# Moving the expert output bias and last expert's sum into the closing PE step, and reshaping the handover from half products to full products

A Trainium2 kernel in raw Bass, reviewed for correctness before it was run.

## The reference

~~~python
import numpy as np
import jax
import jax.numpy as jnp
def _softmax(x, axis=-1):
    return jax.nn.softmax(x, axis=axis)
def _gelu(x):
    return jax.nn.gelu(x, approximate=True)
def _silu(x):
    return jax.nn.silu(x)
def _sigmoid(x):
    return jax.nn.sigmoid(x)
def _layernorm(x, axis=-1, eps=1e-05):
    m = jnp.mean(x, axis=axis, keepdims=True)
    v = jnp.var(x, axis=axis, keepdims=True)
    return (x - m) / jnp.sqrt(v + eps)
def _scatter_add(tgt, idx, src, axis=0):
    return tgt.at[idx].add(src)
def _segment_sum(src, seg, n):
    return jax.ops.segment_sum(src, seg, n)
kernel_name = 'mk_xattn_ffn_d2_seqx_r8_d4ed20'
def setup_inputs(seed: int=0):
    np.random.seed(seed)
    _w = jnp.asarray
    def _rec_inputs():
        import jax
        import jax.numpy as jnp
        _rk = jax.random.key(seed)
        x = 7.22e-05 + 1 * jax.random.normal(jax.random.fold_in(_rk, 1), (2, 512, 128), jnp.float32)
        _lenS = 512 - jax.random.randint(jax.random.fold_in(_rk, 7), (2,), 0, max(1, 512 // 4) + 1, jnp.int32)
        _lenS2 = 32 - jax.random.randint(jax.random.fold_in(_rk, 8), (2,), 0, max(1, 32 // 4) + 1, jnp.int32)
        _ctx_768P = jax.random.normal(jax.random.fold_in(_rk, 11), (2, 16, 96), jnp.float32)
        _ctx_768c = jax.random.dirichlet(jax.random.fold_in(_rk, 511), 0.3 * jnp.ones((16,), jnp.float32), (2, 32))
        _ctx_768t = jnp.einsum('bsk,bkd->bsd', _ctx_768c, _ctx_768P)
        _ctx_768t = _ctx_768t * jax.lax.rsqrt(jnp.mean(jnp.square(_ctx_768t)) + 1e-12) * 0.953939
        ctx_768 = -0.000191848 + 0.999787 * (_ctx_768t + 0.3 * jax.random.normal(jax.random.fold_in(_rk, 611), (2, 32, 96), jnp.float32))
        return (x, ctx_768)
    x, ctx_768 = _rec_inputs()
    def _L0_xattn_setup():
        import jax, jax.numpy as jnp
        import numpy as np
        B, LQ, LK = (4, 256, 256)
        D1, D2, H = (128, 96, 128)
        key = jax.random.key(seed)
        ks = jax.random.split(key, 9)
        s1, s2, sh = (1.0 / np.sqrt(D1), 1.0 / np.sqrt(D2), 1.0 / np.sqrt(H))
        return {'query': jax.random.normal(ks[0], (B, LQ, D1), jnp.float32), 'key': jax.random.normal(ks[1], (B, LK, D2), jnp.float32), 'value': jax.random.normal(ks[2], (B, LK, D2), jnp.float32), 'Wq': jax.random.normal(ks[3], (D1, H), jnp.float32) * s1, 'bq': jax.random.normal(ks[4], (H,), jnp.float32) * s1, 'Wk': jax.random.normal(ks[5], (D2, H), jnp.float32) * s2, 'bk': jax.random.normal(ks[6], (H,), jnp.float32) * s2, 'Wv': jax.random.normal(ks[7], (D2, H), jnp.float32) * s2, 'bv': jax.random.normal(ks[8], (H,), jnp.float32) * s2}
    _L0_xattn_all = _L0_xattn_setup()
    _L0_xattn_in = {k: v for k, v in _L0_xattn_all.items() if k in ('Wq', 'bq', 'Wk', 'bk', 'Wv', 'bv')}
    del _L0_xattn_all
    def _L0_ffn_setup():
        import jax, jax.numpy as jnp
        import numpy as np
        from jax import lax
        T, B, I, M, O = (32, 64, 128, 128, 128)
        def _xavier(key, shape):
            fan_out, fan_in = shape
            limit = float(np.sqrt(6.0 / (fan_in + fan_out)))
            return jax.random.uniform(key, shape, jnp.float32, -limit, limit)
        key = jax.random.key(seed)
        ks = jax.random.split(key, 9)
        x = jax.random.normal(ks[0], (T, B, I), jnp.float32)
        return {'x': x, 'wf': _xavier(ks[1], (M, I)), 'uf': _xavier(ks[2], (M, M)), 'bf': jnp.zeros((M,), jnp.float32), 'wi': _xavier(ks[3], (M, I)), 'ui': _xavier(ks[4], (M, M)), 'bi': jnp.zeros((M,), jnp.float32), 'wc': _xavier(ks[5], (M, I)), 'uc': _xavier(ks[6], (M, M)), 'bc': jnp.zeros((M,), jnp.float32), 'wo': _xavier(ks[7], (O, I)), 'uo': _xavier(ks[8], (O, M)), 'bo': jnp.zeros((O,), jnp.float32), 'in_c': jnp.zeros((M,), jnp.float32)}
    _L0_ffn_all = _L0_ffn_setup()
    _L0_ffn_in = {k: v for k, v in _L0_ffn_all.items() if k in ('wf', 'uf', 'bf', 'wi', 'ui', 'bi', 'wc', 'uc', 'bc', 'wo', 'uo', 'bo', 'in_c')}
    del _L0_ffn_all
    def _L1_xattn_setup():
        import jax, jax.numpy as jnp
        import numpy as np
        HEADS = 16
        DIM_HEAD = 64
        QUERY_DIM = 128
        CONTEXT_DIM = 96
        INNER = HEADS * DIM_HEAD
        SCALE = DIM_HEAD ** (-0.5)
        key = jax.random.key(seed)
        ks = jax.random.split(key, 7)
        B, Sq, Skv = (4, 256, 256)
        x = jax.random.normal(ks[0], (B, Sq, QUERY_DIM), dtype=jnp.float32)
        context = jax.random.normal(ks[1], (B, Skv, CONTEXT_DIM), dtype=jnp.float32)
        w_q = jax.random.normal(ks[2], (QUERY_DIM, INNER), dtype=jnp.float32) / np.sqrt(QUERY_DIM)
        w_k = jax.random.normal(ks[3], (CONTEXT_DIM, INNER), dtype=jnp.float32) / np.sqrt(CONTEXT_DIM)
        w_v = jax.random.normal(ks[4], (CONTEXT_DIM, INNER), dtype=jnp.float32) / np.sqrt(CONTEXT_DIM)
        w_o = jax.random.normal(ks[5], (INNER, QUERY_DIM), dtype=jnp.float32) / np.sqrt(INNER)
        b_o = jax.random.normal(ks[6], (QUERY_DIM,), dtype=jnp.float32) * 0.02
        return {'x': x, 'context': context, 'w_q': w_q, 'w_k': w_k, 'w_v': w_v, 'w_o': w_o, 'b_o': b_o}
    _L1_xattn_all = _L1_xattn_setup()
    _L1_xattn_in = {k: v for k, v in _L1_xattn_all.items() if k in ('w_q', 'w_k', 'w_v', 'w_o', 'b_o')}
    del _L1_xattn_all
    def _L1_ffn_setup():
        import jax, jax.numpy as jnp
        import numpy as np
        D_MODEL = 128
        N_EXPERTS = 8
        TOP_K = 2
        FFN_HIDDEN = 4 * D_MODEL
        key = jax.random.key(seed)
        ks = jax.random.split(key, 6)
        def xavier(k, shape):
            fan_in, fan_out = (shape[-2], shape[-1])
            lim = jnp.sqrt(6.0 / (fan_in + fan_out))
            return jax.random.uniform(k, shape, jnp.float32, -lim, lim)
        x = jax.random.normal(ks[0], (4, 256, D_MODEL), jnp.float32)
        w_gate = xavier(ks[1], (N_EXPERTS, D_MODEL))
        W1 = xavier(ks[2], (N_EXPERTS, D_MODEL, FFN_HIDDEN))
        b1 = jnp.zeros((N_EXPERTS, FFN_HIDDEN), jnp.float32)
        W2 = xavier(ks[3], (N_EXPERTS, FFN_HIDDEN, D_MODEL))
        b2 = jnp.zeros((N_EXPERTS, D_MODEL), jnp.float32)
        return {'x': x, 'w_gate': w_gate, 'W1': W1, 'b1': b1, 'W2': W2, 'b2': b2}
    _L1_ffn_all = _L1_ffn_setup()
    _L1_ffn_in = {k: v for k, v in _L1_ffn_all.items() if k in ('w_gate', 'W1', 'b1', 'W2', 'b2')}
    del _L1_ffn_all
    return {'x': x, 'ctx_768': ctx_768, 'L0_xattn_Wq': _L0_xattn_in['Wq'], 'L0_xattn_bq': _L0_xattn_in['bq'], 'L0_xattn_Wk': _L0_xattn_in['Wk'], 'L0_xattn_bk': _L0_xattn_in['bk'], 'L0_xattn_Wv': _L0_xattn_in['Wv'], 'L0_xattn_bv': _L0_xattn_in['bv'], 'L0_ffn_wf': _L0_ffn_in['wf'], 'L0_ffn_uf': _L0_ffn_in['uf'], 'L0_ffn_bf': _L0_ffn_in['bf'], 'L0_ffn_wi': _L0_ffn_in['wi'], 'L0_ffn_ui': _L0_ffn_in['ui'], 'L0_ffn_bi': _L0_ffn_in['bi'], 'L0_ffn_wc': _L0_ffn_in['wc'], 'L0_ffn_uc': _L0_ffn_in['uc'], 'L0_ffn_bc': _L0_ffn_in['bc'], 'L0_ffn_wo': _L0_ffn_in['wo'], 'L0_ffn_uo': _L0_ffn_in['uo'], 'L0_ffn_bo': _L0_ffn_in['bo'], 'L0_ffn_in_c': _L0_ffn_in['in_c'], 'L1_xattn_w_q': _L1_xattn_in['w_q'], 'L1_xattn_w_k': _L1_xattn_in['w_k'], 'L1_xattn_w_v': _L1_xattn_in['w_v'], 'L1_xattn_w_o': _L1_xattn_in['w_o'], 'L1_xattn_b_o': _L1_xattn_in['b_o'], 'L1_ffn_w_gate': _L1_ffn_in['w_gate'], 'L1_ffn_W1': _L1_ffn_in['W1'], 'L1_ffn_b1': _L1_ffn_in['b1'], 'L1_ffn_W2': _L1_ffn_in['W2'], 'L1_ffn_b2': _L1_ffn_in['b2']}
def reference(x, ctx_768, L0_xattn_Wq, L0_xattn_bq, L0_xattn_Wk, L0_xattn_bk, L0_xattn_Wv, L0_xattn_bv, L0_ffn_wf, L0_ffn_uf, L0_ffn_bf, L0_ffn_wi, L0_ffn_ui, L0_ffn_bi, L0_ffn_wc, L0_ffn_uc, L0_ffn_bc, L0_ffn_wo, L0_ffn_uo, L0_ffn_bo, L0_ffn_in_c, L1_xattn_w_q, L1_xattn_w_k, L1_xattn_w_v, L1_xattn_w_o, L1_xattn_b_o, L1_ffn_w_gate, L1_ffn_W1, L1_ffn_b1, L1_ffn_W2, L1_ffn_b2):
    import jax
    import jax.numpy as jnp
    def _L0_xattn_ref(query, key, value, Wq, bq, Wk, bk, Wv, bv):
        import jax, jax.numpy as jnp
        import numpy as np
        B, LQ, LK = (4, 256, 256)
        D1, D2, H = (128, 96, 128)
        q = jnp.einsum('bqd,dh->bqh', query, Wq) + bq
        k = jnp.einsum('bkd,dh->bkh', key, Wk) + bk
        v = jnp.einsum('bkd,dh->bkh', value, Wv) + bv
        scores = jnp.einsum('bqh,bkh->bqk', q, k)
        weights = jax.nn.softmax(scores, axis=-1)
        return jnp.einsum('bqk,bkh->bqh', weights, v)
    def _L0_ffn_ref(x, wf, uf, bf, wi, ui, bi, wc, uc, bc, wo, uo, bo, in_c):
        import jax, jax.numpy as jnp
        import numpy as np
        from jax import lax
        T, B, I, M, O = (32, 64, 128, 128, 128)
        def _xavier(key, shape):
            fan_out, fan_in = shape
            limit = float(np.sqrt(6.0 / (fan_in + fan_out)))
            return jax.random.uniform(key, shape, jnp.float32, -limit, limit)
        batch = x.shape[1]
        c0 = jnp.broadcast_to(in_c, (batch, in_c.shape[0]))
        def step(c, xt):
            ft = jax.nn.sigmoid(xt @ wf.T + c @ uf.T + bf)
            it = jax.nn.sigmoid(xt @ wi.T + c @ ui.T + bi)
            gt = jnp.tanh(xt @ wc.T + c @ uc.T + bc)
            c = ft * c + it * gt
            return (c, None)
        c_final, _ = lax.scan(step, c0, x)
        h = jnp.tanh(jnp.einsum('tbi,oi->tbo', x, wo) + c_final @ uo.T + bo)
        return h
    def _L1_xattn_ref(x, context, w_q, w_k, w_v, w_o, b_o):
        import jax, jax.numpy as jnp
        import numpy as np
        HEADS = 16
        DIM_HEAD = 64
        QUERY_DIM = 128
        CONTEXT_DIM = 96
        INNER = HEADS * DIM_HEAD
        SCALE = DIM_HEAD ** (-0.5)
        B, Sq, _ = x.shape
        Skv = context.shape[1]
        q = (x @ w_q).reshape(B, Sq, HEADS, DIM_HEAD).transpose(0, 2, 1, 3)
        k = (context @ w_k).reshape(B, Skv, HEADS, DIM_HEAD).transpose(0, 2, 1, 3)
        v = (context @ w_v).reshape(B, Skv, HEADS, DIM_HEAD).transpose(0, 2, 1, 3)
        sim = jnp.einsum('bhid,bhjd->bhij', q, k) * SCALE
        attn = jax.nn.softmax(sim, axis=-1)
        out = jnp.einsum('bhij,bhjd->bhid', attn, v)
        out = out.transpose(0, 2, 1, 3).reshape(B, Sq, INNER)
        return out @ w_o + b_o
    def _L1_ffn_ref(x, w_gate, W1, b1, W2, b2):
        import jax, jax.numpy as jnp
        import numpy as np
        D_MODEL = 128
        N_EXPERTS = 8
        TOP_K = 2
        FFN_HIDDEN = 4 * D_MODEL
        B, S, D = x.shape
        flat_x = x.reshape(-1, D)
        gate = jax.nn.softmax(flat_x @ w_gate.T, axis=-1)
        topk_scores, topk_idx = jax.lax.top_k(gate, TOP_K)
        cw = (jax.nn.one_hot(topk_idx, N_EXPERTS, dtype=flat_x.dtype) * topk_scores[..., None]).sum(axis=1)
        h = jax.nn.gelu(jnp.einsum('td,edh->teh', flat_x, W1) + b1, approximate=False)
        y = jnp.einsum('teh,ehd->ted', h, W2) + b2
        out = jnp.einsum('ted,te->td', y, cw)
        return out.reshape(B, S, D)
    x = x + _L0_xattn_ref(_layernorm(x, axis=-1), ctx_768, ctx_768, L0_xattn_Wq, L0_xattn_bq, L0_xattn_Wk, L0_xattn_bk, L0_xattn_Wv, L0_xattn_bv)
    x = x + _L0_ffn_ref(_layernorm(x, axis=-1), L0_ffn_wf, L0_ffn_uf, L0_ffn_bf, L0_ffn_wi, L0_ffn_ui, L0_ffn_bi, L0_ffn_wc, L0_ffn_uc, L0_ffn_bc, L0_ffn_wo, L0_ffn_uo, L0_ffn_bo, L0_ffn_in_c)
    x = x + _L1_xattn_ref(_layernorm(x, axis=-1), ctx_768, L1_xattn_w_q, L1_xattn_w_k, L1_xattn_w_v, L1_xattn_w_o, L1_xattn_b_o)
    x = x + _L1_ffn_ref(_layernorm(x, axis=-1), L1_ffn_w_gate, L1_ffn_W1, L1_ffn_b1, L1_ffn_W2, L1_ffn_b2)
    return x
_drawn_inputs = setup_inputs
def setup_inputs(seed=0):
    import zlib
    import numpy as np
    out = dict(_drawn_inputs(seed))
    spreads = {'L0_ffn_bf': (0.0, 0.8),
     'L0_ffn_bi': (0.0, 0.758),
     'L0_ffn_bc': (0.0, 0.434),
     'L0_ffn_bo': (0.0, 0.1),
     'L0_ffn_in_c': (0.0, 0.428),
     'L1_ffn_b1': (0.0, 0.32),
     'L1_ffn_b2': (0.0, 0.1)}
    factors = {'L0_xattn_bk': 8.0, 'L0_ffn_uf': 4.889, 'L0_ffn_ui': 3.04, 'L1_xattn_b_o': 3.823}
    for name, (base, spread) in spreads.items():
        noise = np.random.default_rng([zlib.crc32(name.encode()), seed]).standard_normal(out[name].shape)
        drawn = base * np.exp(spread * noise) if base else spread * noise
        out[name] = jnp.asarray(drawn.astype(out[name].dtype))
    for name, factor in factors.items():
        out[name] = (out[name] * factor).astype(out[name].dtype)
    return out
~~~

## The kernel before

This version passed the check below.

Parts that the change does not touch are left out, as marked.

~~~python
from contextlib import ExitStack
import concourse.bass as bass
from concourse import mybir
F32 = mybir.dt.float32
F32R = mybir.dt.float32r
ALU = mybir.AluOpType
ACT = mybir.ActivationFunctionType
X = mybir.AxisListType.X
P = 128
B = 2
S = 512
T = S // P
D = 128
C = 96
J = 32
H = 16
DH = 64
HC = H * DH // P
KC = H * J // P
HPC = P // J
E = 8
F = 512
FC = F // P
LAG = 2
PAIR = 2 * FC
EPS = 1e-5
LOWEST = -3e38
WARM_UP = 8
PACK0 = [("ctxT", B * J), ("wq0", D), ("wk0", D), ("wv0", D), ("centre", D), ("bq0", 1)]
PACK1 = [("ident", P), ("bandmask", T), ("descend", E), ("minus_half", T), ("euler", T * E), ("bias_f", 4),
         ("in_c", 1), ("wgT", E), ("b1", E * FC)]
ROUTER0, TURN1, ROUTER1, TURN_COMBINE, OUTPUT_BIAS = 1, 3, 5, 12, 14
XH1 = 4
SHIFT0, X_LO1, SHIFT1, COMBINE_T, ACC = 2, 4, 6, 13, 14
def two_layers(nc, i, out):
    ctx = ExitStack()
    with ctx:
        def sb(name, shape, dt=F32):
            return ctx.enter_context(nc.sbuf_tensor(name, shape, dt))
        def sem(name):
            return ctx.enter_context(nc.semaphore(name))
        psum = ctx.enter_context(nc.psum_tensor("psum", [P, 8, 512], F32))
        def bank(n):
            return psum[:, n, :]
        def overlay(name, shapes, whole):
            words = whole[1]
            for d in whole[2:]:
                words *= d
            space, at, views = sb(name, [P, words]), 0, []
            for shape in [whole, *shapes]:
                n = 1
                for d in shape[1:]:
                    n *= d
                start = 0 if shape is whole else at
                at = at if shape is whole else at + n
                assert at <= words
                names = " ".join("abcd"[:len(shape) - 1])
# ... lines 58 to 60 left out
        def packed(name, parts):
            space, at, views = sb(name, [P, sum(n for _, n in parts)]), 0, {}
            for part, n in parts:
                views[part] = space[:, at:at + n]
                at += n
            return space, views
# ... lines 67 to 76 left out
        setup1, v1 = packed("setup1", PACK1)
        ident, bandmask, descend = v1["ident"], v1["bandmask"], v1["descend"]
        minus_half, euler, bias_f, in_c = v1["minus_half"], v1["euler"], v1["bias_f"], v1["in_c"]
        wgT_in, b1 = v1["wgT"], v1["b1"].rearrange("p (e c) -> p e c", c=FC)
# ... lines 81 to 116 left out
        combine = sb("combine", [P, B * T, E])
        combineT = sb("combineT", [E, B * S])
        cwb, gates, keep_c, new_c, c1x2, c2x2, hT, v1_band = overlay("cwb", [
            [D, 2, 3, S], [D, S], [D, S], [D, S], [D, S], [D, B, S], [P, HC, B, HPC, J]], [P, E, B * S])
        hid, wk1, wv1 = overlay("hid", [[C, HC, P], [C, HC, P]], [P, 2, B * S])
        part, wo1 = overlay("part", [[P, HC, D]], [P, 2, S])
        acc, wq1 = overlay("acc", [[D, HC, P]], [D, B * S])
        combine_dram = nc.dram_tensor("combine_dram", [E, B * S], F32, kind="Internal").ap()
        w1 = sb("w1", [D, E, FC, P])
        w2 = sb("w2", [P, E, FC, D])
        b2 = sb("b2", [E, D])
        w1h = sb("w1h", [D, 2, FC, P], F32R)
        w1l = sb("w1l", [D, 2, FC, P], F32R)
        w2h = sb("w2h", [P, 2, FC, D], F32R)
        w2l = sb("w2l", [P, 2, FC, D], F32R)
# ... lines 132 to 136 left out
        x_in, w1_in, w2_in = ([sem(f"{a}_in{n}") for n in range(2)] for a in ("x", "w1", "w2"))
        cwb_in = [sem(f"cwb_in{n}") for n in range(3)]
        (setup0_in, setup1_in, xT_in, gate_in, wq1_in, wkv1_in, wo1_in, bo1_in, b2_in, combine_out, out_done) = (
            sem(n) for n in ("setup0_in", "setup1_in", "xT_in", "gate_in", "wq1_in", "wkv1_in", "wo1_in", "bo1_in",
                             "b2_in", "combine_out", "out_done"))
        zeros_ready = sem("zeros_ready")
        dve_step, pool_step = sem("dve_step"), sem("pool_step")
# ... lines 144 to 146 left out
        kv0_psum, k0_ready, v0_ready = sem("kv0_psum"), sem("k0_ready"), sem("v0_ready")
        key0_psum, key0_ready = sem("key0_psum"), sem("key0_ready")
        wq1T_psum, wq1T_ready, band_zero = sem("wq1T_psum"), sem("wq1T_ready"), sem("band_zero")
        kv1_psum, k1_ready, v1_ready = sem("kv1_psum"), sem("k1_ready"), sem("v1_ready")
        key1_psum, key1_ready = sem("key1_psum"), sem("key1_ready")
        val1_psum, val1_ready = sem("val1_psum"), sem("val1_ready")
        moments_ready, rstd_ready, xn_ready = sem("moments_ready"), sem("rstd_ready"), sem("xn_ready")
        xT_psum, xT_ready = sem("xT_psum"), sem("xT_ready")
        s0_psum, sh0_ready, e0_ready, p0_ready = sem("s0_psum"), sem("sh0_ready"), sem("e0_ready"), sem("p0_ready")
        p0T_psum, p0T_ready, o0_psum = sem("p0T_psum"), sem("p0T_ready"), sem("o0_psum")
        z_psum, gates_ready, c_ready = sem("z_psum"), sem("gates_ready"), sem("c_ready")
        ho_psum, hT_ready, h_psum = sem("ho_psum"), sem("hT_ready"), sem("h_psum")
        x2_ready, x2b_ready = sem("x2_ready"), sem("x2b_ready")
        s1_psum, max1_done, sh1_ready, e1_ready = sem("s1_psum"), sem("max1_done"), sem("sh1_ready"), sem("e1_ready")
        sum1_done, r1_ready, p1_ready = sem("sum1_done"), sem("r1_ready"), sem("p1_ready")
        p1T_psum, p1T_ready, o1_step = sem("p1T_psum"), sem("p1T_ready"), sem("o1_step")
        xl_ready, logit_psum, gexp_arg, gexp_ready = sem("xl_ready"), sem("logit_psum"), sem("gexp_arg"), sem("gexp_ready")
        combine_ready, combineT_psum, combineT_ready = sem("combine_ready"), sem("combineT_psum"), sem("combineT_ready")
        b2_psum, acc_ready = sem("b2_psum"), sem("acc_ready")
        w1_split, w2_split = sem("w1_split"), sem("w2_split")
        mm1_done, mm2_done = sem("mm1_done"), sem("mm2_done")
        gelu_done, hi_done, lo_done = sem("gelu_done"), sem("hi_done"), sem("lo_done")
        y_used, sum_ready, y_turned, res_ready = sem("y_used"), sem("sum_ready"), sem("y_turned"), sem("res_ready")
        x_v = i["x"].rearrange("b (p i) d -> b p i d", i=T)
        out_v = out.rearrange("b (p i) d -> b p i d", i=T)
        block = ctx.enter_context(nc.Block())
        @block.sync
        def _(sp):
            sp.dma_start(xT[:, :, :], i["xT"]).then_inc(xT_in, 16)
            for b in range(B):
                sp.dma_start(x[:, b], x_v[b]).then_inc(x_in[b], 16)
            sp.dma_start(gate_T[:, :, :], i["gate_T"]).then_inc(gate_in, 16)
            sp.dma_start(wq1[:, :, :], i["wq1"]).then_inc(wq1_in, 16)
            sp.dma_start(wo1[:, :, :], i["wo1"]).then_inc(wo1_in, 16)
            sp.dma_start(w1[:, 0:2], i["w1"][:, 0:2]).then_inc(w1_in[0], 16)
            sp.dma_start(w2[:, 0:2], i["w2"][:, 0:2]).then_inc(w2_in[0], 16)
            sp.dma_start(w1[:, 2:E], i["w1"][:, 2:E]).then_inc(w1_in[1], 16)
            sp.dma_start(w2[:, 2:E], i["w2"][:, 2:E]).then_inc(w2_in[1], 16)
            sp.wait_ge(combineT_ready, B)
            sp.dma_start(combine_dram, combineT[:, :]).then_inc(combine_out, 16)
            sp.wait_ge(combine_out, 16)
            for n, (e, m) in enumerate(((0, 1), (1, 1), (2, E - 2))):
                sp.dma_start(cwb[:, e:e + m, :], combine_dram[e:e + m, :].partition_broadcast(P)).then_inc(cwb_in[n], 16)
            for b in range(B):
                sp.wait_ge(res_ready, b + 1)
# ... lines 192 to 194 left out
        def _(pool):
# ... lines 196 to 205 left out
            def power(n, b):
                pool.wait_ge(moments_ready, B * n + b + 1)
                done(pool.tensor_scalar(var_eps[:, b, :], moments[:, b, :, 1], EPS, None, ALU.add))
                pool.tensor_tensor(rstd[:, b, :], var_eps[:, b, :], minus_half, ALU.pow).then_inc(rstd_ready, 1)
            pool.wait_ge(setup0_in, 16)
            pool.tensor_scalar(bq0_wide[:, :], centre, 0.0, bq0, ALU.mult, ALU.add).then_inc(bq_wide_ready, 1)
            pool.wait_ge(setup1_in, 16)
            for b in range(B):
                power(0, b)
            for e in range(2):
                for b in range(B):
                    if e == 1:
                        power(1, b)
                split(w1[:, e], w1h[:, e], w1l[:, e], w1_in[0]).then_inc(w1_split, 1)
                split(w2[:, e], w2h[:, e], w2l[:, e], w2_in[0]).then_inc(w2_split, 1)
            pool.wait_ge(bo1_in, 16)
            for b in range(B):
                power(2, b)
            for b in range(B):
                pool.wait_ge(xT_psum, B + b + 1)
                pool.tensor_tensor(x[:, b], x[:, b], bo1[:, :].unsqueeze(1).to_broadcast([P, T, D]),
                                   ALU.add).then_inc(x2b_ready, 1)
            for t in range(B * T):
                if t == 6:
# ... lines 230 to 233 left out
                pool.tensor_tensor(probs1[:, t % 2], shifted1[:, t % 3],
                                   small1[:, 2, t % 3, :].unsqueeze(2).to_broadcast([P, H, J]),
                                   ALU.mult).then_inc(p1_ready, 1)
            power(3, 1)
            for b in range(B):
# ... lines 239 to 241 left out
            with pool.Fori(2, E // 2 + 1) as it:
                for k in range(2):
                    e = it * 2 + (k - 2)
                    pool.wait_ge(mm1_done, it * PAIR + (k * FC - FC))
                    split(w1[:, bass.ds(e, 1), :, :].rearrange("d e c p -> d (e c) p"), w1h[:, k], w1l[:, k],
                          w1_in[1]).then_inc(w1_split, 1)
                    pool.wait_ge(mm2_done, it * PAIR + (k * FC - FC))
                    split(w2[:, bass.ds(e, 1), :, :].rearrange("p e c d -> p (e c) d"), w2h[:, k], w2l[:, k],
                          w2_in[1]).then_inc(w2_split, 1)
        @block.scalar
        def _(act):
# ... lines 253 to 256 left out
            act.dma_start(bo1[:, :], i["bo1"].partition_broadcast(P)).then_inc(bo1_in, 16)
            act.dma_start(b2[:, :], i["b2"]).then_inc(b2_in, 16)
            def copy(o, x):
                return nc.scalar.activation(o, x, ACT.Copy)
# ... lines 261 to 287 left out
            def gate(t, n):
                act.wait_ge(z_psum, 3 * t + n + 1)
                nc.scalar.activation(gates[:, t, n, :], bank(2 + 3 * t + n), ACT.Tanh,
                                     bias=(bias_t0, bias_t1)[t][:, n:n + 1],
                                     scale=0.5 if n < 2 else 1.0).then_inc(gates_ready, 1)
            def evacuate_val1(b):
                act.wait_ge(val1_psum, b + 1)
# ... lines 295 to 320 left out
            for t in range(B * T):
# ... lines 322 to 330 left out
                copy(probs1T[:, t % 2], bank(6 - t % 2)).then_inc(p1T_ready, 1)
            for u in range(2 * PAIR):
                k = u % PAIR
                act.wait_ge(mm1_done, u + 1)
                if u >= 4:
                    act.wait_ge(lo_done, u - 3)
                nc.scalar.activation(hid_half[:, u % 4, :], bank(6 + u % 2), ACT.Gelu,
                                     bias=b1[:, k // FC, k % FC:k % FC + 1]).then_inc(gelu_done, 1)
                act.wait_ge(gelu_done, u + 1)
                if u >= 8:
                    act.wait_ge(mm2_done, u - 7)
                copy(hh_half[:, u % 8, :], hid_half[:, u % 4, :]).then_inc(hi_done, 1)
                if u == XH1:
                    evacuate_xh(1)
            with act.Fori(2, E // 2 + 1) as it:
                for k in range(PAIR):
                    u = it * PAIR + k
                    act.wait_ge(mm1_done, u + 1)
                    act.wait_ge(lo_done, u - 1)
                    h_in = psum[:, 4 + 2 * (k % 2):6 + 2 * (k % 2), :].rearrange("p a n -> p (a n)")
                    nc.scalar.activation(hid[:, k % 2, :], h_in, ACT.Gelu,
                                         bias=b1[:, bass.ds(it * 2 + (k // FC - 2), 1), k % FC]).then_inc(gelu_done, 1)
                    act.wait_ge(gelu_done, u + 1)
                    act.wait_ge(mm2_done, u - 3)
                    copy(hh[:, k % 4, :], hid[:, k % 2, :]).then_inc(hi_done, 1)
        @block.tensor
        def _(pe):
            def mm(o, lhsT, rhs, start=True, stop=True):
                return nc.tensor.matmul(o, lhsT, rhs, start=start, stop=stop, skip_group_check=True)
            def turn(o, x, k=P):
                return nc.tensor.transpose(o, x, ident[0:k, 0:k])
            def turn_x(src, b):
                for t in range(T):
                    last = turn(bank(b)[:, P * t:P * t + P], src[:, b, t, :])
                last.then_inc(xT_psum, 1)
            pe.wait_ge(zeros_ready, 1)
            for _ in range(WARM_UP):
                mm(bank(0)[:, 0:P], xn[:, 0, 0, :], xn[:, 0, 0, :])
            pe.wait_ge(setup0_in, 16)
            mm(bank(7)[:, 0:D], wq0, centre).then_inc(wq0T_psum, 1)
            mm(bank(6)[:, 0:B * J], wk0[0:C + 1, :], ctxT[0:C + 1, :]).then_inc(kv0_psum, 1)
            pe.wait_ge(k0_ready, 1)
            pe.wait_ge(bq_wide_ready, 1)
            k0 = k0T[:, :, :].rearrange("d b j -> d (b j)")
            mm(bank(5)[:, 0:B * J], wq0T[:, :], k0)
            mm(bank(5)[:, B * J:2 * B * J], bq0_wide[:, :], k0).then_inc(key0_psum, 1)
            pe.wait_ge(ctx_rep_ready, 1)
            for b in range(B):
                last = mm(bank(4)[:, P * b:P * b + P], ctx_rep[:, b, :, :].rearrange("c i j -> c (i j)"), wv0[0:C + 1, :])
            last.then_inc(kv0_psum, 1)
            pe.wait_ge(key0_ready, 1)
            pe.wait_ge(xT_in, 16)
            for b in range(B):
                for t in range(T):
                    last = mm(bank(2 + b)[:, J * t:J * t + J], xT[:, b, P * t:P * t + P], key0[:, b, :])
                last.then_inc(s0_psum, 1)
            def keys_values1(n, w):
                pe.wait_ge(wkv1_in, 32)
                for c in range(HC):
                    last = mm(bank(n)[:, B * J * c:B * J * (c + 1)], w[:, c, :], ctxT[0:C, :])
                last.then_inc(kv1_psum, 1)
            keys_values1(7, wv1)
            pe.wait_ge(setup1_in, 16)
            for b in range(B):
                pe.wait_ge(p0_ready, b + 1)
                turn(bank(2 + b)[:, 0:P], probs0[:, b].rearrange("p i j -> p (i j)")).then_inc(p0T_psum, 1)
            for b in range(B):
                pe.wait_ge(p0T_ready, b + 1)
                pe.wait_ge(v0_ready, b + 1)
                mm(bank(b), probs0T[:, b, :], v0_band[:, b].rearrange("p i d -> p (i d)")).then_inc(o0_psum, 1)
            pe.wait_ge(gate_uT_ready, 1)
            pe.wait_ge(c0x2_ready, 1)
            for n in range(3):
                last = mm(bank(2)[:, n:n + 1], gate_uT[:, n, :], c0x2[:, :])
            last.then_inc(const_psum, 1)
            keys_values1(5, wk1)
# ... lines 407 to 417 left out
            for n in range(3):
                mm(bank(2 + n), gate_T[:, n, :], xT[:, 0, :]).then_inc(z_psum, 1)
            pe.wait_ge(k1_ready, 1)
            pe.wait_ge(wq1T_ready, 2)
# ... lines 422 to 433 left out
            for n in range(3):
                mm(bank(5 + n), gate_uT[:, n, :], c1x2, start=False).then_inc(z_psum, 1)
            def values1(b):
                for k in range(KC):
# ... lines 438 to 445 left out
            for b in range(B):
                mm(bank(b), gate_uT[:, 3, :], c2x2, start=False).then_inc(ho_psum, 1)
            for b in range(B):
                pe.wait_ge(hT_ready, b + 1)
# ... lines 450 to 456 left out
            def scores1(t):
                b, n = t // T, t % T
                pe.wait_ge(xT_ready, B + b + 1)
                if t >= 3:
                    pe.wait_ge(sh1_ready, t - 2)
                mm(bank(2 + t % 3), xT[:, b, P * n:P * n + P],
                   key1[:, b].rearrange("d h j -> d (h j)")).then_inc(s1_psum, 1)
            def turn1(t):
# ... lines 465 to 467 left out
                for k in range(KC):
                    last = turn(bank(6 - t % 2)[:, P * k:P * k + P],
                                probs1[:, t % 2, HPC * k:HPC * k + HPC, :].rearrange("p h j -> p (h j)"))
                last.then_inc(p1T_psum, 1)
            def attend1(t):
                b, n = t // T, t % T
                pe.wait_ge(p1T_ready, t + 1)
                for k in range(KC):
                    last = mm(bank(7 if b == 0 else 1)[:, D * n:D * n + D], probs1T[:, t % 2, k, :], val1[:, b, k, :],
                              start=(k == 0), stop=(k == KC - 1))
                last.then_inc(o1_step, 1)
# ... lines 479 to 482 left out
            for t in range(B * T):
# ... lines 484 to 490 left out
                turn1(t)
            def three_passes(banks, wh, wl, xh, xl, start, stop):
                for n, (w, x) in enumerate(((wh, xh), (wh, xl), (wl, xh))):
                    for half, o in enumerate(banks):
                        last = mm(bank(o), w, x[:, S * half:S * half + S], start=start and n == 0, stop=stop and n == 2)
                return last
            def router(b):
                pe.wait_ge(xl_ready, b + 1)
                for t in range(T):
                    cols = slice(S * b + P * t, S * b + P * t + P)
                    o = bank(3)[:, E * (T * b + t):E * (T * b + t) + E]
                    mm(o, xh[:, cols], wgT[:, 0, :], stop=False)
                    mm(o, xh[:, cols], wgT[:, 1, :], start=False, stop=False)
                    last = mm(o, xl[:, cols], wgT[:, 0, :], start=False)
                last.then_inc(logit_psum, 1)
            def turn_combine():
                pe.wait_ge(combine_ready, 1)
                for b in range(B):
                    for t in range(T):
                        last = turn(bank(4 + b)[0:E, P * t:P * t + P], combine[:, T * b + t, :])
                    last.then_inc(combineT_psum, 1)
            def output_bias():
                pe.wait_ge(combineT_ready, B)
                pe.wait_ge(b2_in, 16)
                for b in range(B):
                    mm(bank(4 + b), b2[:, :], combineT[:, S * b:S * b + S]).then_inc(b2_psum, 1)
            def half_product1(u):
                half, k = u // PAIR, u % PAIR
                if k == 0:
                    pe.wait_ge(xl_ready, half + 1)
                if k % FC == 0:
                    pe.wait_ge(w1_split, k // FC + 1)
                if u == 0:
                    pe.wait_ge(p1T_ready, B * T - 1)
                if u >= 2:
                    pe.wait_ge(gelu_done, u - 1)
                cols = slice(S * half, S * half + S)
                three_passes((6 + u % 2,), w1h[:, k // FC, k % FC, :], w1l[:, k // FC, k % FC, :], xh[:, cols],
                             xl[:, cols], True, True).then_inc(mm1_done, 1)
            def half_product2(u):
                half, k = u // PAIR, u % PAIR
                if k % FC == 0:
                    pe.wait_ge(w2_split, k // FC + 1)
                pe.wait_ge(lo_done, u + 1)
                three_passes((2 * (k // FC) + half,), w2h[:, k // FC, k % FC, :], w2l[:, k // FC, k % FC, :],
                             hh_half[:, u % 8, :], hl_half[:, u % 8, :], k % FC == 0,
                             k % FC == FC - 1).then_inc(mm2_done, 1)
            attend1(B * T - 1)
            for u in range(2 * PAIR):
                half_product1(u)
                if u == ROUTER0:
                    router(0)
                if u == TURN1:
                    pe.wait_ge(xn_ready, B + 2)
                    turn_x(xn, 1)
                if u == ROUTER1:
                    router(1)
                if u == TURN_COMBINE:
                    turn_combine()
                if u == OUTPUT_BIAS:
                    output_bias()
                if u >= LAG:
                    half_product2(u - LAG)
            def product2(k, e, u):
                slot = k // FC
                if k % FC == 0:
                    pe.wait_ge(w2_split, e + 1)
                    pe.wait_ge(y_used, e * 2 - 2)
                pe.wait_ge(lo_done, u + 1)
                three_passes((2 * slot, 2 * slot + 1), w2h[:, slot, k % FC, :], w2l[:, slot, k % FC, :],
                             hh[:, k % 4, :], hl[:, k % 4, :], k % FC == 0, k % FC == FC - 1).then_inc(mm2_done, 1)
            def pair(it, first):
                for k in range(PAIR):
                    u, slot = it * PAIR + k, k // FC
                    if k % FC == 0:
                        pe.wait_ge(w1_split, it * 2 + (slot - 1))
                    pe.wait_ge(gelu_done, u - 1)
                    three_passes((4 + 2 * (k % 2), 5 + 2 * (k % 2)), w1h[:, slot, k % FC, :], w1l[:, slot, k % FC, :],
                                 xh[:, :], xl[:, :], True, True).then_inc(mm1_done, 1)
                    if k >= LAG:
                        product2(k - LAG, it * 2 + ((k - LAG) // FC - 2), u - LAG)
                    elif first:
                        half_product2(u - LAG)
                    else:
                        product2(PAIR + k - LAG, None, u - LAG)
            pe.wait_ge(acc_ready, B)
            pair(2, True)
            with pe.Fori(3, E // 2 + 1) as it:
                pair(it, False)
            for k in range(PAIR - LAG, PAIR):
                product2(k, E - 1, E // 2 * PAIR + k)
            for b in range(B):
                pe.wait_ge(sum_ready, B * (E - 1) + b + 1)
                for t in range(T):
                    last = turn(bank(b)[:, D * t:D * t + D], acc[:, S * b + P * t:S * b + P * t + P])
                last.then_inc(y_turned, 1)
        @block.vector
        def _(dve):
            v = nc.vector
            steps = [0]
            def done(ins):
                steps[0] += 1
                ins.then_inc(dve_step, 1)
                dve.wait_ge(dve_step, steps[0])
            def take_moments(b):
                for t in range(T):
                    last = v.bn_stats(stats[:, b, t, :], x[:, b, t, :])
                done(last)
                for t in range(T):
                    last = v.bn_aggr(moments[:, b, t, :], stats[:, b, t, :])
                last.then_inc(moments_ready, 1)
            def normalize(n, b):
                dve.wait_ge(rstd_ready, B * n + b + 1)
                for t in range(T):
                    last = v.tensor_scalar(xn[:, b, t, :], x[:, b, t, :], moments[:, b, t, 0:1], rstd[:, b, t:t + 1],
                                           ALU.subtract, ALU.mult)
                last.then_inc(xn_ready, 1)
            def wide(a, n):
# ... lines 609 to 630 left out
            for b in range(B):
# ... lines 632 to 634 left out
                for t in range(T):
                    last = v.scalar_tensor_tensor(out=raw0[:, b, t, :], in0=s[:, t, :], scalar=rstd[:, b, t:t + 1],
                                                  in1=bias0[:, b, :], op0=ALU.mult, op1=ALU.add)
                done(last)
                done(v.tensor_reduce(small0[:, 0, b, :], raw0[:, b], X, ALU.max))
# ... lines 640 to 642 left out
            for b in range(B):
                dve.wait_ge(e0_ready, b + 1)
                done(v.tensor_reduce(small0[:, 1, b, :], shifted0[:, b], X, ALU.add))
                done(v.reciprocal(small0[:, 2, b, :], small0[:, 1, b, :]))
                v.tensor_tensor(probs0[:, b], shifted0[:, b], wide(small0[:, 2, b, :], J), ALU.mult).then_inc(p0_ready, 1)
                v.tensor_tensor(v0_band[:, b], bank(4)[:, P * b:P * b + P].unsqueeze(1).to_broadcast([P, T, D]),
                                wide(bandmask, D), ALU.mult).then_inc(v0_ready, 1)
            v.tensor_scalar(c0x2[:, :], in_c, 2.0, None, ALU.mult).then_inc(c0x2_ready, 1)
            done(v.tensor_copy(wgT[:, 0, :], wgT_in))
            v.tensor_tensor(wgT[:, 1, :], wgT_in, wgT[:, 0, :].bitcast(F32), ALU.subtract)
# ... lines 653 to 673 left out
            done(v.scalar_tensor_tensor(out=new_c, in0=gates[:, 0, 1, :], scalar=1.0, in1=gates[:, 0, 2, :],
                                        op0=ALU.add, op1=ALU.mult))
            v.tensor_tensor(c1x2, keep_c, new_c, ALU.add).then_inc(c_ready, 1)
            dve.wait_ge(c_ready, 1)
            dve.wait_ge(gates_ready, 4)
# ... lines 679 to 682 left out
            v.scalar_tensor_tensor(out=c2x2, in0=keep_c, scalar=0.5, in1=new_c, op0=ALU.mult,
                                   op1=ALU.add).then_inc(c_ready, 1)
            for b in range(B):
                dve.wait_ge(h_psum, b + 1)
                v.tensor_tensor(flat(x[:, b]), bank(6 + b), flat(x[:, b]), ALU.add).then_inc(x2_ready, 1)
                dve.wait_ge(x2_ready, b + 1)
                take_moments(b)
# ... lines 690 to 699 left out
            def sum1(t):
                dve.wait_ge(e1_ready, t + 1)
                v.tensor_reduce(small1[:, 1, t % 3, :], shifted1[:, t % 3], X, ALU.add).then_inc(sum1_done, 1)
            def reciprocal1(t):
                dve.wait_ge(sum1_done, t + 1)
                v.reciprocal(small1[:, 2, t % 3, :], small1[:, 1, t % 3, :]).then_inc(r1_ready, 1)
            def attended(b):
                dve.wait_ge(o1_step, T * (b + 1))
                dve.wait_ge(x2b_ready, b + 1)
                done(v.tensor_tensor(flat(x[:, b]), bank(7 if b == 0 else 1), flat(x[:, b]), ALU.add))
                take_moments(b)
            def x_lo(b):
# ... lines 712 to 728 left out
            x_lo(0)
            gs, gp, eq, first, rest, com = (a[:, :, :] for a in (g_shift, g_prob, g_eq, g_first, g_rest, combine))
            small = [g_small[:, n] for n in range(4)]
            down = descend.unsqueeze(1).to_broadcast([P, B * T, E])
# ... lines 733 to 741 left out
            def pick_first():
                dve.wait_ge(gexp_arg, B)
                done(v.scalar_tensor_tensor(out=eq, in0=gs, scalar=0.0, in1=down, op0=ALU.is_equal, op1=ALU.mult))
                first_of(first)
            def pick_second():
                done(v.scalar_tensor_tensor(out=rest, in0=first, scalar=LOWEST, in1=gs, op0=ALU.mult, op1=ALU.add))
                done(v.tensor_reduce(small[2], rest, X, ALU.max))
                done(v.tensor_tensor(eq, rest, wide(small[2], E), ALU.is_equal))
            def both_picks():
                done(v.tensor_tensor(eq, eq, down, ALU.mult))
                first_of(com)
                done(v.tensor_tensor(eq, com, first, ALU.add))
            def router_weights():
                dve.wait_ge(gexp_ready, B)
                done(v.tensor_reduce(small[1], gp, X, ALU.add))
                done(v.reciprocal(small[2], small[1]))
                done(v.tensor_tensor(gp, gp, wide(small[2], E), ALU.mult))
                v.tensor_tensor(com, eq, gp, ALU.mult).then_inc(combine_ready, 1)
            def weigh(half, slot, e):
                cols = slice(S * half, S * half + S)
                static = isinstance(e, int)
                dve.wait_ge(mm2_done, e * FC + 3 * FC)
                for n in range(1 if static and e == 0 else 3):
                    dve.wait_ge(cwb_in[n], 16)
                if not static or e >= 1:
                    dve.wait_ge(sum_ready, e * 2 + (half - 1))
                w = cwb[:, e, cols] if static else cwb[:, bass.ds(e, 1), cols].rearrange("p e n -> p (e n)")
                v.tensor_tensor(part[:, half], bank(2 * slot + half), w, ALU.mult).then_inc(y_used, 1)
                dve.wait_ge(y_used, e * 2 + (half + 1))
                v.tensor_tensor(acc[:, cols], acc[:, cols], part[:, half], ALU.add).then_inc(sum_ready, 1)
            attended(1)
            for u in range(2 * PAIR):
                dve.wait_ge(hi_done, u + 1)
                if u >= 8:
                    dve.wait_ge(mm2_done, u - 7)
                v.tensor_tensor(hl_half[:, u % 8, :], hid_half[:, u % 4, :], hh_half[:, u % 8, :].bitcast(F32),
                                ALU.subtract).then_inc(lo_done, 1)
                if u == 0:
                    normalize(3, 1)
                if u == X_LO1:
                    x_lo(1)
                if u == SHIFT0:
                    router_shift(0)
                if u == SHIFT1:
                    router_shift(1)
                if u == SHIFT1 + 1:
                    pick_first()
                if u == SHIFT1 + 2:
                    pick_second()
                if u == SHIFT1 + 3:
                    both_picks()
                if u == SHIFT1 + 5:
                    router_weights()
                if u == COMBINE_T:
                    for b in range(B):
                        dve.wait_ge(combineT_psum, b + 1)
                        v.tensor_copy(combineT[:, S * b:S * b + S], bank(4 + b)[0:E, :]).then_inc(combineT_ready, 1)
                if u == ACC:
                    for b in range(B):
                        dve.wait_ge(b2_psum, b + 1)
                        v.tensor_copy(acc[:, S * b:S * b + S], bank(4 + b)).then_inc(acc_ready, 1)
            for half in range(2):
                weigh(half, 0, 0)
            with dve.Fori(2, E // 2 + 1) as it:
                for k in range(PAIR):
                    u = it * PAIR + k
                    dve.wait_ge(hi_done, u + 1)
                    dve.wait_ge(mm2_done, u - 3)
                    v.tensor_tensor(hl[:, k % 4, :], hid[:, k % 2, :], hh[:, k % 4, :].bitcast(F32),
                                    ALU.subtract).then_inc(lo_done, 1)
                    if k in (1, 2):
                        weigh(k - 1, 1, it * 2 - 3)
                    if k in (5, 6):
                        weigh(k - 5, 0, it * 2 - 2)
            for half in range(2):
                weigh(half, 1, E - 1)
            for b in range(B):
                dve.wait_ge(y_turned, b + 1)
                v.tensor_tensor(flat(x[:, b]), bank(b), flat(x[:, b]), ALU.add).then_inc(res_ready, 1)
NAMES = ["x", "xT", "setup0", "setup1", "gate_T", "wq1", "wk1", "wv1", "wo1", "bo1", "w1", "w2", "b2"]
def lay_out(a):
    import numpy as np
    def rows(parts, pack):
        out = np.zeros((P, sum(n for _, n in pack)), np.float32)
        at = 0
        for name, n in pack:
            p = parts[name]
            out[:p.shape[0], at:at + n] = p
            at += n
        return out
    one = np.ones((1, B * J), np.float32)
    ident = np.eye(P, dtype=np.float32)
    p = np.arange(P)[:, None]
    setup0 = {
# ... lines 836 to 838 left out
        "wv0": np.concatenate([a["L0_xattn_Wv"], a["L0_xattn_bv"][None]]),
        "centre": ident - np.float32(1 / D),
        "bq0": a["L0_xattn_bq"][:, None],
    }
    setup1 = {
        "ident": ident,
        "bandmask": (p // J == np.arange(T)).astype(np.float32),
        "descend": np.tile(np.arange(E, 0, -1, dtype=np.float32), (P, 1)),
# ... lines 847 to 853 left out
    return {
# ... lines 855 to 865 left out
        "w2": a["L1_ffn_W2"].reshape(E, FC, P, D).transpose(2, 0, 1, 3),
        "b2": a["L1_ffn_b2"],
    }
def kernel(**inputs):
    import numpy as np
    import concourse.bacc as bacc
    from concourse.bass_utils import run_bass_kernel_spmd
    laid = lay_out({n: np.asarray(x) for n, x in inputs.items()})
    nc = bacc.Bacc("TRN2", target_bir_lowering=False, num_devices=1)
    arrays, views = {}, {}
    for name in NAMES:
        a = np.ascontiguousarray(laid[name])
        arrays[f"in_{name}"] = a
        views[name] = nc.dram_tensor(f"in_{name}", a.shape, mybir.dt.from_np(a.dtype), kind="ExternalInput").ap()
    out = nc.dram_tensor("out_x", (B, S, D), F32, kind="ExternalOutput").ap()
# ... lines 881 to 884 left out
~~~

## The change

The change takes the output bias product and its PSUM-to-SBUF copy out of the half-product phase. Expert 0's result now goes straight into `acc` and is later scaled in place by its combine weight, while `turn_combine` hides behind the first full-width product because the bank pairs 4/5 and 6/7 swap roles. At the end, the PE accumulates the bias (`combineT` against `b2`), the transposed `acc` and the transposed last `part` in the output banks. The last DVE addition therefore drops out, and most of the closing transposes overlap the last expert's weighing.

~~~diff
--- before.py
+++ after.py
@@ -28,11 +28,11 @@
 WARM_UP = 8
 PACK0 = [("ctxT", B * J), ("wq0", D), ("wk0", D), ("wv0", D), ("centre", D), ("bq0", 1)]
 PACK1 = [("ident", P), ("bandmask", T), ("descend", E), ("minus_half", T), ("euler", T * E), ("bias_f", 4),
          ("in_c", 1), ("wgT", E), ("b1", E * FC)]
-ROUTER0, TURN1, ROUTER1, TURN_COMBINE, OUTPUT_BIAS = 1, 3, 5, 12, 14
+ROUTER0, TURN1, ROUTER1 = 1, 4, 7
 XH1 = 4
-SHIFT0, X_LO1, SHIFT1, COMBINE_T, ACC = 2, 4, 6, 13, 14
+SHIFT0, X_LO1, SHIFT1 = 2, 5, 7
 def two_layers(nc, i, out):
     ctx = ExitStack()
     with ctx:
         def sb(name, shape, dt=F32):
@@ -161,9 +161,8 @@
         sum1_done, r1_ready, p1_ready = sem("sum1_done"), sem("r1_ready"), sem("p1_ready")
         p1T_psum, p1T_ready, o1_step = sem("p1T_psum"), sem("p1T_ready"), sem("o1_step")
         xl_ready, logit_psum, gexp_arg, gexp_ready = sem("xl_ready"), sem("logit_psum"), sem("gexp_arg"), sem("gexp_ready")
         combine_ready, combineT_psum, combineT_ready = sem("combine_ready"), sem("combineT_psum"), sem("combineT_ready")
-        b2_psum, acc_ready = sem("b2_psum"), sem("acc_ready")
         w1_split, w2_split = sem("w1_split"), sem("w2_split")
         mm1_done, mm2_done = sem("mm1_done"), sem("mm2_done")
         gelu_done, hi_done, lo_done = sem("gelu_done"), sem("hi_done"), sem("lo_done")
         y_used, sum_ready, y_turned, res_ready = sem("y_used"), sem("sum_ready"), sem("y_turned"), sem("res_ready")
@@ -346,9 +345,9 @@
                 for k in range(PAIR):
                     u = it * PAIR + k
                     act.wait_ge(mm1_done, u + 1)
                     act.wait_ge(lo_done, u - 1)
-                    h_in = psum[:, 4 + 2 * (k % 2):6 + 2 * (k % 2), :].rearrange("p a n -> p (a n)")
+                    h_in = psum[:, 6 - 2 * (k % 2):8 - 2 * (k % 2), :].rearrange("p a n -> p (a n)")
                     nc.scalar.activation(hid[:, k % 2, :], h_in, ACT.Gelu,
                                          bias=b1[:, bass.ds(it * 2 + (k // FC - 2), 1), k % FC]).then_inc(gelu_done, 1)
                     act.wait_ge(gelu_done, u + 1)
                     act.wait_ge(mm2_done, u - 3)
@@ -508,13 +507,8 @@
                 for b in range(B):
                     for t in range(T):
                         last = turn(bank(4 + b)[0:E, P * t:P * t + P], combine[:, T * b + t, :])
                     last.then_inc(combineT_psum, 1)
-            def output_bias():
-                pe.wait_ge(combineT_ready, B)
-                pe.wait_ge(b2_in, 16)
-                for b in range(B):
-                    mm(bank(4 + b), b2[:, :], combineT[:, S * b:S * b + S]).then_inc(b2_psum, 1)
             def half_product1(u):
                 half, k = u // PAIR, u % PAIR
                 if k == 0:
                     pe.wait_ge(xl_ready, half + 1)
@@ -544,12 +538,8 @@
                     pe.wait_ge(xn_ready, B + 2)
                     turn_x(xn, 1)
                 if u == ROUTER1:
                     router(1)
-                if u == TURN_COMBINE:
-                    turn_combine()
-                if u == OUTPUT_BIAS:
-                    output_bias()
                 if u >= LAG:
                     half_product2(u - LAG)
             def product2(k, e, u):
                 slot = k // FC
@@ -563,27 +553,41 @@
                 for k in range(PAIR):
                     u, slot = it * PAIR + k, k // FC
                     if k % FC == 0:
                         pe.wait_ge(w1_split, it * 2 + (slot - 1))
-                    pe.wait_ge(gelu_done, u - 1)
-                    three_passes((4 + 2 * (k % 2), 5 + 2 * (k % 2)), w1h[:, slot, k % FC, :], w1l[:, slot, k % FC, :],
+                    if first and k == 0:
+                        pe.wait_ge(gelu_done, u)
+                    elif first and k == 1:
+                        pe.wait_ge(combineT_ready, B)
+                    else:
+                        pe.wait_ge(gelu_done, u - 1)
+                    three_passes((6 - 2 * (k % 2), 7 - 2 * (k % 2)), w1h[:, slot, k % FC, :], w1l[:, slot, k % FC, :],
                                  xh[:, :], xl[:, :], True, True).then_inc(mm1_done, 1)
+                    if first and k == 0:
+                        turn_combine()
                     if k >= LAG:
                         product2(k - LAG, it * 2 + ((k - LAG) // FC - 2), u - LAG)
                     elif first:
                         half_product2(u - LAG)
                     else:
                         product2(PAIR + k - LAG, None, u - LAG)
-            pe.wait_ge(acc_ready, B)
             pair(2, True)
             with pe.Fori(3, E // 2 + 1) as it:
                 pair(it, False)
             for k in range(PAIR - LAG, PAIR):
                 product2(k, E - 1, E // 2 * PAIR + k)
-            for b in range(B):
-                pe.wait_ge(sum_ready, B * (E - 1) + b + 1)
-                for t in range(T):
-                    last = turn(bank(b)[:, D * t:D * t + D], acc[:, S * b + P * t:S * b + P * t + P])
+            pe.wait_ge(b2_in, 16)
+            pe.wait_ge(y_used, B * (E - 1))
+            for b in range(B):
+                pe.wait_ge(sum_ready, B * (E - 2) + b + 1)
+                for t in range(T):
+                    cols = slice(S * b + P * t, S * b + P * t + P)
+                    mm(bank(b)[:, D * t:D * t + D], combineT[:, cols], b2[:, :], stop=False)
+                    mm(bank(b)[:, D * t:D * t + D], acc[:, cols], ident, start=False, stop=False)
+            for b in range(B):
+                pe.wait_ge(y_used, B * (E - 1) + b + 1)
+                for t in range(T):
+                    last = mm(bank(b)[:, D * t:D * t + D], part[:, b, P * t:P * t + P], ident, start=False)
                 last.then_inc(y_turned, 1)
         @block.vector
         def _(dve):
             v = nc.vector
@@ -756,20 +760,20 @@
                 done(v.tensor_reduce(small[1], gp, X, ALU.add))
                 done(v.reciprocal(small[2], small[1]))
                 done(v.tensor_tensor(gp, gp, wide(small[2], E), ALU.mult))
                 v.tensor_tensor(com, eq, gp, ALU.mult).then_inc(combine_ready, 1)
-            def weigh(half, slot, e):
+            def weigh(half, slot, e, last=False):
                 cols = slice(S * half, S * half + S)
                 static = isinstance(e, int)
                 dve.wait_ge(mm2_done, e * FC + 3 * FC)
-                for n in range(1 if static and e == 0 else 3):
+                for n in range(1, 2 if static and e == 1 else 3):
                     dve.wait_ge(cwb_in[n], 16)
-                if not static or e >= 1:
-                    dve.wait_ge(sum_ready, e * 2 + (half - 1))
+                dve.wait_ge(sum_ready, e * 2 + (half - 1))
                 w = cwb[:, e, cols] if static else cwb[:, bass.ds(e, 1), cols].rearrange("p e n -> p (e n)")
                 v.tensor_tensor(part[:, half], bank(2 * slot + half), w, ALU.mult).then_inc(y_used, 1)
-                dve.wait_ge(y_used, e * 2 + (half + 1))
-                v.tensor_tensor(acc[:, cols], acc[:, cols], part[:, half], ALU.add).then_inc(sum_ready, 1)
+                if not last:
+                    dve.wait_ge(y_used, e * 2 + (half + 1))
+                    v.tensor_tensor(acc[:, cols], acc[:, cols], part[:, half], ALU.add).then_inc(sum_ready, 1)
             attended(1)
             for u in range(2 * PAIR):
                 dve.wait_ge(hi_done, u + 1)
                 if u >= 8:
@@ -789,33 +793,41 @@
                 if u == SHIFT1 + 2:
                     pick_second()
                 if u == SHIFT1 + 3:
                     both_picks()
-                if u == SHIFT1 + 5:
+                if u == 12:
                     router_weights()
-                if u == COMBINE_T:
+                if u in (13, 14):
+                    half = u - 13
+                    dve.wait_ge(mm2_done, PAIR * half + FC)
+                    v.tensor_copy(acc[:, S * half:S * half + S], bank(half)).then_inc(y_used, 1)
+                if u == 15:
                     for b in range(B):
                         dve.wait_ge(combineT_psum, b + 1)
                         v.tensor_copy(combineT[:, S * b:S * b + S], bank(4 + b)[0:E, :]).then_inc(combineT_ready, 1)
-                if u == ACC:
-                    for b in range(B):
-                        dve.wait_ge(b2_psum, b + 1)
-                        v.tensor_copy(acc[:, S * b:S * b + S], bank(4 + b)).then_inc(acc_ready, 1)
-            for half in range(2):
-                weigh(half, 0, 0)
-            with dve.Fori(2, E // 2 + 1) as it:
+            def pair(it, first):
                 for k in range(PAIR):
                     u = it * PAIR + k
                     dve.wait_ge(hi_done, u + 1)
                     dve.wait_ge(mm2_done, u - 3)
                     v.tensor_tensor(hl[:, k % 4, :], hid[:, k % 2, :], hh[:, k % 4, :].bitcast(F32),
                                     ALU.subtract).then_inc(lo_done, 1)
-                    if k in (1, 2):
-                        weigh(k - 1, 1, it * 2 - 3)
+                    if first and k == 2:
+                        dve.wait_ge(cwb_in[0], 16)
+                        dve.wait_ge(y_used, B)
+                        for half in range(2):
+                            cols = slice(S * half, S * half + S)
+                            v.tensor_tensor(acc[:, cols], acc[:, cols], cwb[:, 0, cols],
+                                            ALU.mult).then_inc(sum_ready, 1)
+                    if k in ((3, 4) if first else (1, 2)):
+                        weigh((k + 1) % 2 if not first else k - 3, 1, it * 2 - 3)
                     if k in (5, 6):
                         weigh(k - 5, 0, it * 2 - 2)
+            pair(2, True)
+            with dve.Fori(3, E // 2 + 1) as it:
+                pair(it, False)
             for half in range(2):
-                weigh(half, 1, E - 1)
+                weigh(half, 1, E - 1, last=True)
             for b in range(B):
                 dve.wait_ge(y_turned, b + 1)
                 v.tensor_tensor(flat(x[:, b]), bank(b), flat(x[:, b]), ALU.add).then_inc(res_ready, 1)
 NAMES = ["x", "xT", "setup0", "setup1", "gate_T", "wq1", "wk1", "wv1", "wo1", "bo1", "w1", "w2", "b2"]
~~~

## The check

The check is the build for the chip, then a run in the instruction-level simulator with its race detector on. The run must end, and the outputs must be finite and agree with the reference within bounds. The ways it can end:

A. it passes
B. a data race: two accesses to the same memory (SBUF, PSUM or DRAM) that nothing orders, a PSUM bank conflict among them
C. a semaphore race: a wait that different increments can meet, or an increment or clear that is not ordered with a wait and can change what the wait sees
D. deadlock or hang: instructions wait on each other for ever, whether the build finds the cycle, the simulator stops, or the run times out
E. NaN or inf turns up in an output or on the way
F. wrong values: finite, but they differ from the reference by more than the check allows
G. a read of memory that was never written or still holds another tile's data, or an access out of bounds
H. the build refuses the kernel: no space, an operand or instruction that the hardware rules do not allow, or a check of the builder such as low-precision accumulation
I. the chip stops the program with an error

## The review, before the run

**Closing accumulation, banks 0 and 1 (least trusted).** For each `b`, the first loop runs over `t = 0..3`. It issues `mm(bank(b)[:, D*t:D*t+D], combineT[:, cols], b2[:, :], stop=False)` with the default `start=True`, then the `acc` product with `start=False`. Only a second loop adds `part` with `start=False`. Four accumulation groups, 128 columns each, are thus open at once in one 2 KiB bank on all four quadrants.

The Trainium skill's page "PSUM — Partial Sum Buffer" says a starting matmul clears the written-bits of the whole bank on the quadrants it writes, leaving the data. A later matmul without start overwrites where the bit is clear.

For one bank:
- t=0: start clears the bank, columns 0–127 are set, and `acc` adds correctly.
- t=1, t=2 and t=3: each start clears the bits of all earlier column blocks.
- After the loop only columns 384–511 have their bits set.
- The `part` products for t=0, 1, 2 overwrite; only t=3 accumulates.

Three quarters of the tokens would lose the `b2` term and experts 0–6, keeping only expert 7's weighted part. That is finite and far from the reference. `skip_group_check=True` in `mm` silences the simulator's group check. In the visible code, `router` and `attend1` finish each group before the next start in that bank; no visible older group relies on surviving another start.

**Ordering at the end.** `y_used >= 14` means expert 6's banks 0/1 are read. `sum_ready >= 13, 14` is expert 6's addition. `y_used >= 15, 16` covers the last `part`. `last=True` leaves `acc` unwritten afterwards. `y_turned` orders the final DVE read. Safe.

**Layouts.** `combineT[:, cols]` is [8,128] and `b2` is [8,128], giving [tokens, D]. `acc` and `part` times `ident` give the transpose. Safe.

**Expert 0.** Bank 0 is complete at `mm2_done` 4 and bank 1 at 12. The DVE waits `PAIR * half + FC`, that is 4 and 12. The two copies make `y_used` 2, which product2 of expert 2 needs (`e * 2 - 2`). The in-place scale waits `cwb_in[0]` and `y_used >= B`, and makes `sum_ready` 2.

**Weigh counts.** For e=1 the waits are `sum_ready` 1 and 2 and `y_used` 3 and 4. Every later expert adds two to each. The static trip and `Fori(3, 5)` cover it=2, 3, 4 once. `range(1, 2 ...)` waits for the right `cwb_in` slice for e=1, and both later slices otherwise.

**Bank swap.** PE and ACT both use 6/7 for even k and 4/5 for odd k. At u=16 the PE waits `gelu_done >= 16`, so both half banks are drained. At u=17 it waits `combineT_ready >= B`, so banks 4/5 have been read. At u=18 `gelu_done >= 17` suffices.

**Deadlock.** DVE step 15 increments `lo_done` before waiting on `combineT_psum`. `turn_combine` needs u=16's product, `gelu_done` 16 and `combine_ready` (DVE step 12). None of these needs DVE step 15 to finish. No cycle.

**Moved router steps.** `turn_x` at 4 feeds `evacuate_xh(1)` at ACT step 4, `x_lo(1)` at DVE step 5, then `router(1)` and its shift at 7. Bank 1 is rewritten only after `xl_ready` 2. Bank 3 is rewritten by half product 12, long after the logits are read. Safe.

**`hid`, `hh`, `hl` reuse.** At u=16 and 17, `lo_done` 15 and 16 cover the half slots; these waits are unchanged. Safe.

**Uninitialised reads and bounds.** None found; `b2_in` is waited for.

Chances: A 8%, B 3%, C 1%, D 2%, E 1%, F 82%, G 1%, H 2%, I 0%.

Forecast: F.

## The result

The version gave wrong values.

~~~text
output 0 (2, 512, 128): relative error 1.463e-01 (under 2e-2 is asked for); farthest at (0, 389, 82): -0.5010971426963806 for 1.402845859527588
~~~

## The repair

A later version passed the same check. Against the failing version:

~~~diff
--- before.py
+++ after.py
@@ -575,19 +575,19 @@
                 pair(it, False)
             for k in range(PAIR - LAG, PAIR):
                 product2(k, E - 1, E // 2 * PAIR + k)
             pe.wait_ge(b2_in, 16)
             pe.wait_ge(y_used, B * (E - 1))
             for b in range(B):
                 pe.wait_ge(sum_ready, B * (E - 2) + b + 1)
                 for t in range(T):
                     cols = slice(S * b + P * t, S * b + P * t + P)
-                    mm(bank(b)[:, D * t:D * t + D], combineT[:, cols], b2[:, :], stop=False)
+                    mm(bank(b)[:, D * t:D * t + D], combineT[:, cols], b2[:, :], start=(t == 0), stop=False)
                     mm(bank(b)[:, D * t:D * t + D], acc[:, cols], ident, start=False, stop=False)
             for b in range(B):
                 pe.wait_ge(y_used, B * (E - 1) + b + 1)
                 for t in range(T):
                     last = mm(bank(b)[:, D * t:D * t + D], part[:, b, P * t:P * t + P], ident, start=False)
                 last.then_inc(y_turned, 1)
         @block.vector
         def _(dve):
             v = nc.vector
~~~

## Why

**The fault.** Each output bank receives four token blocks of 128 columns, and their accumulation groups are left open together. The first closing loop opens a group for each `t` and issues two of its three terms:

`mm(bank(b)[:, D * t:D * t + D], combineT[:, cols], b2[:, :], stop=False)`
`mm(bank(b)[:, D * t:D * t + D], acc[:, cols], ident, start=False, stop=False)`

`mm` defaults to `start=True`, so the bias product of every `t` is a starting matmul. The third term, `part[:, b, P * t:P * t + P]` with `start=False`, comes only in a later loop, after all four starts.

The page "PSUM — Partial Sum Buffer" in the Trainium skill states that a starting matmul clears the written-bits of its whole 2 KiB bank on the quadrants it writes, and leaves the data. A later matmul without start overwrites wherever the bit is clear. Each output here spans 128 partitions, so every start clears all four quadrants of the bank.

**The order of events in one bank.**
- `t = 0`: the start sets bits on columns 0–127, and `acc` adds to the bias there.
- `t = 1`: the start clears those bits and sets columns 128–255, and `acc` adds.
- `t = 2` and `t = 3` do the same, so at the end only columns 384–511 have their bits set.
- The `part` products for `t = 0, 1, 2` find clear bits and overwrite bias plus `acc`. Only `t = 3` adds.

Because of `last=True`, `acc` holds experts 0 to 6 and `part` holds expert 7. Three quarters of the tokens therefore receive expert 7's weighted term alone from the expert layer, and lose `b2` and the other seven experts. All values stay finite, so the failure shows only in the comparison.

The reported worst point agrees. `x_v` splits rows as `(p i)` with `i=T`, and 389 = 4 · 97 + 1, so row 389 is partition 97 with `t = 1`, one of the three overwritten blocks. That is one point; the message does not list the errors of the other blocks.

`skip_group_check=True` is set in `mm`. Whether the simulator's group check would have refused these groups without it was not run.

The previous version was safe here because it placed four independent transposes in the bank. Nothing accumulated onto them, so clearing the bits did no harm.

**The repair.** One line changes: the bias product gets `start=(t == 0)`. The start at `t = 0` clears the bank's bits once. For `t = 1, 2, 3` the bias product has no start, finds its columns clear, overwrites the expert results left there, and sets the bits. Nothing clears them afterwards, so `acc` and then `part` both add in every block. The blocks use disjoint columns, which this idiom requires. Each bank gets its own start, since `t` begins again at 0 for each `b`.

This cures the cause, and the version with it passed the check. The `stop` arguments play no part; the same page measured no effect from the last-matmul flag. The rest of the larger change, namely the bank swap, the moved router steps, the in-place scaling by `cwb[:, 0, cols]` and the new semaphore counts, is untouched by the repair and passed with it.

**Not settled.** The error of 1.463e-01 was not derived from the lost terms.

## On a chip

The fault would do harm on a chip: by the skill's PSUM page, trn2 clears the bits of the whole bank at each start, so the later `part` products overwrite the sums in three of the four blocks and no error is raised. The output would be wrong and only a comparison with a reference would show it; no chip run is shown.

## The review in hindsight

The review was right in both cause and letter. The deciding step was to refuse to judge each `t` block alone: it noticed that "Four accumulation groups, 128 columns each, are thus open at once in one 2 KiB bank", and then followed the written-bits start by start until "only columns 384–511 have their bits set".

From there it could say which blocks lose which terms, and the reported row 389, which is `t = 1`, falls in a block it named. It also separated this place from `router` and `attend1`, where each group ends before the next start in that bank.

The places it called safe (the `y_used` and `sum_ready` counts, the bank swap, the order of `turn_combine`) stayed unchanged in the version that passed.

## What to carry to other kernels

When a change turns single matmuls or transposes into accumulation groups that share a PSUM bank, list the matmuls in program order and track the written-bits for the whole bank, not for each column slice. If any group receives a further term after another group's start in the same bank and quadrant, the first such term overwrites instead of adding. For groups on disjoint columns, set start on the first matmul issued in each bank and quadrant alone, check that it covers every quadrant the other groups write there, and let the other groups' first matmuls overwrite onto clear bits. Look closely where the simulator's group check is switched off.
